# A change to a kernel

A Trainium2 kernel in raw Bass. Each change is traced through the code before it is run; then its result is given, and at the end why.

## The kernel

This version passes the check below. Parts that the changes do not touch are left out, as marked.

~~~python
from contextlib import ExitStack
import concourse.bass as bass
from concourse import mybir
ALU = mybir.AluOpType
ACT = mybir.ActivationFunctionType
AX = mybir.AxisListType
F32 = mybir.dt.float32
BF16 = mybir.dt.bfloat16
U8 = mybir.dt.uint8
F32R = mybir.dt.float32r
P = 128
B = 2
NT = 8
TPB = NT // B
# ... lines 15 to 19 left out
        self.engine, self.semaphore, self.made = engine, semaphore, 0
    def add(self, instruction):
        instruction.then_inc(self.semaphore, 1)
        self.made += 1
    def settle(self):
        self.engine.wait_ge(self.semaphore, self.made)
def build(nc, a, out):
    S = a["x"].shape[1]
    D = a["x"].shape[2]
    NC = a["ctx_1024"].shape[1]
    H0 = a["L0_xattn_Wq"].shape[1] // D
    NK = S + NC
# ... lines 32 to 35 left out
    FT = F1 // P
    SC1 = 16 ** -0.5
    HM = a["mask_Bx16xSxS2_bk1"].shape[1]
    DH = D // HM
    SC16 = float(DH) ** -0.5
    PK = 64
# ... lines 42 to 45 left out
    BK = HM // 4
# ... lines 47 to 52 left out
    with ExitStack() as ctx:
        def sb(name, shape, dt=F32):
            return ctx.enter_context(nc.sbuf_tensor(name, shape, dt))
        def sem(name):
            return ctx.enter_context(nc.semaphore(name))
        bank = ctx.enter_context(nc.psum_tensor("bank", [P, 8, 512], F32))
# ... lines 59 to 78 left out
        HI, LO = range(2)
        kvT = [sb(f"kvT_{n}", [P, B, NK + NK % 2], F32R) for n in ("hi", "lo")]
        kv_lat = [sb(f"kv_lat_{n}", [P, NT, D], F32R) for n in ("hi", "lo")]
        kv_ctx = [sb(f"kv_ctx_{n}", [NC, B, D], F32R) for n in ("hi", "lo")]
# ... lines 83 to 87 left out
        vrow, nrow = {}, 0
        for n in VROWS:
            k = vsrc[n].shape[0] // D
            vrow[n] = (nrow, k)
            nrow += k
        FIRST = 2 * H0
        vec_rows0 = sb("vec_rows0", [FIRST, D])
        vec_rows = sb("vec_rows", [nrow - FIRST, D])
        vec_cols = sb("vec_cols", [P, nrow])
        bq0_scaled = sb("bq0_scaled", [P, H0])
        bv0_wide = sb("bv0_wide", [P, 2, P])
        shared = sb("shared", [P, 4 * H0 * D + B * TPB * NK])
        wq0 = shared[:, 0:H0 * D]
        wkv0 = shared[:, H0 * D:3 * H0 * D]
        wo0 = shared[:, 3 * H0 * D:4 * H0 * D].rearrange("p (h d) -> p h d", h=H0)
        wT0 = sb("wT0", [P, 2, 3, P])
        ab0 = sb("ab0", [P, H0, 2 * P + 1])
        a_now = [sb(f"a_now_{n}", [P, P], F32R) for n in ("hi", "lo")]
        qT = [sb(f"qT_{n}", [P, B, S], F32R) for n in ("hi", "lo")]
        at = 4 * H0 * D
        prob = [shared[:, at + b * TPB * NK:at + (b + 1) * TPB * NK].rearrange("p (i k) -> p i k", i=TPB)
                for b in range(B)]
        SLOT = (0, 1, 2, 0, 1)
        probT = [sb(f"probT_{n}", [P, 3, S], F32R) for n in ("hi", "lo")]
# ... lines 112 to 135 left out
        scratch = sb("scratch", [P, 2 * HM * NC])
        gateT = scratch[0:E, 0:NT * P].rearrange("e (t p) -> e t p", t=NT)
# ... lines 138 to 152 left out
        p1T = scratch[0:NC, 0:NT * P].rearrange("k (t p) -> k t p", t=NT)
        turned = hT[:].rearrange("p a j b s -> p (a j b s)")[:, 0:B * S].rearrange("p (b s) -> p b s", b=B)
        tanh_in = scratch[:, 0:NT * D].rearrange("p (t d) -> p t d", t=NT)
        mask_at = NT * HM * NC // 2
        maskb = shared[:, 0:NT * HM * NC // 4].bitcast(U8).rearrange("p (t n) -> p t n", t=NT)
        assert NT * HM * NC // 4 <= 3 * H0 * D
# ... lines 159 to 172 stand in the diff
        va_pair = sb("va_pair", [P, 2, B, NPAIR, VW])
# ... lines 174 to 181 stand in the diff
        o16 = shared[:, 3 * mask_at // 2:3 * mask_at // 2 + NT * D].rearrange("p (t d) -> p t d", t=NT)
        def late(at, *dims):
            n = 1
            for d in dims:
                n *= d
            v = shared[:, at:at + n]
# ... lines 188 to 190 left out
        tanh_out = shared[:, at:at + 2 * S].rearrange("p (n s) -> p n s", n=2)
        silu = shared[:, at + 2 * S:at + 4 * S].rearrange("p (n s) -> p n s", n=2)
# ... lines 193 to 317 left out
        in_f2 = sem("in_f2")
        in_f3 = sem("in_f3")
        ctx_spread = sem("ctx_spread")
        kv16_in_psum = sem("kv16_in_psum")
# ... lines 322 to 327 stand in the diff
        s16_ok = sem("s16_ok")
        max16_ok = sem("max16_ok")
        p16_ok = sem("p16_ok")
        p16T_in_psum = sem("p16T_in_psum")
# ... lines 332 to 374 left out
        HALF = (NK // 2 + 3) // 4 * 4
        def chunk_keys(c):
            return P if c < TPB else NC
        def scores0(i):
            pair = bank[:, 2 * (i % 2):2 * (i % 2) + 2, :].rearrange("p b n -> p (b n)")
            return pair[:, S - HALF:S - HALF + NK]
# ... lines 381 to 398 left out
        def keep_warm(at, count):
            for _ in range(count):
                nc.tensor.matmul(bank[:, at, :].rearrange("p (n m) -> p n m", n=4), ones[:],
                                 ones[:].unsqueeze(1).to_broadcast([P, 4, P]), start=True, stop=True)
# ... lines 403 to 407 left out
        def _(sp):
# ... lines 409 to 431 left out
            for n in range(2):
                for m, name in enumerate(("Wq", "Wk", "Wv", "Wo")):
                    sp.dma_start(w16[:, n, m, :], a[f"L{n + 2}_xattn_{name}"]).then_inc(in_l16[n], 16)
                sp.dma_start(bo16[:, n, :], a[f"L{n + 2}_xattn_bo"].partition_broadcast(P)).then_inc(in_l16[n], 16)
# ... lines 436 to 448 left out
            for t in range(NT):
                b, i = t // TPB, t % TPB
                sp.dma_start(maskb[:, t, :].rearrange("p (h k) -> p h k", h=HM),
# ... lines 452 to 458 left out
        def _(pool):
# ... lines 460 to 470 left out
            for b in range(B):
                c = slice(TPB * b, TPB * (b + 1))
# ... lines 473 to 487 left out
            def stationary(h):
# ... lines 489 to 491 left out
                own.add(nc.gpsimd.tensor_copy(a_now[HI][:], ab0[:, h, 0:P]))
                own.settle()
                nc.gpsimd.tensor_tensor(a_now[LO][:], ab0[:, h, 0:P], a_now[HI][:].bitcast(F32), ALU.subtract)\
                    .then_inc(a_now_ok, 1)
            stationary(0)
            pool.wait_ge(bias0_ok, 1)
            pool.wait_ge(xn_ok, NT)
            nc.gpsimd.tensor_tensor(x[:], x[:], out_bias0[:].unsqueeze(1).to_broadcast([P, NT, D]), ALU.add)\
# ... lines 500 to 503 left out
            for tile, width, count in ((head_of_row, DH, HM), (half_of_row, PK, 2), (left_of_row, LK, LH)):
                own.add(nc.gpsimd.memset(tile[:], 1.0))
                own.settle()
                own.add(nc.gpsimd.affine_select(out=tile[:], in_=tile[:], compare_op=ALU.is_ge, fill=0.0, base=0,
                                                pattern=[[-width, count]], channel_multiplier=1))
                own.settle()
# ... lines 510 to 515 stand in the diff
            nc.gpsimd.tensor_copy(ctx_left[:], ctxT[:, :, PK:NC].unsqueeze(2).to_broadcast([P, B, LH, LK]))\
                .then_inc(ctx_spread, 1)
            nc.gpsimd.memset(va_pair[:].rearrange("p n b c w -> p (n b c w)"), 0.0).then_inc(va_cleared, 1)
            nc.gpsimd.memset(va_left[:].rearrange("p n b g w -> p (n b g w)"), 0.0).then_inc(va_cleared, 1)
            for e in range(E):
                nc.gpsimd.memset(rank[:, :, e:e + 1], float(E - e)).then_inc(rank_ok, 1)
            def inverse_root(k, batches=range(B)):
                for b in batches:
                    c = slice(TPB * b, TPB * (b + 1))
# ... lines 525 to 527 left out
            def add_bias(k, bias):
                pool.wait_ge(xn_ok, NT * (k + 1))
                nc.gpsimd.tensor_tensor(x[:], x[:], bias.unsqueeze(1).to_broadcast([P, NT, D]), ALU.add)\
# ... lines 531 to 548 left out
            def whole_weights3(m):
                pool.wait_ge(wmax_ok, 2)
                w, c = wn3[:, 4 * IT * m:4 * IT * (m + 1), :], slice(4 * IT * m, 4 * IT * (m + 1))
                own.add(nc.gpsimd.tensor_tensor(w, w, winv3[:, c].unsqueeze(2).to_broadcast([P, 4 * IT, 32]), ALU.mult))
# ... lines 553 to 557 left out
                nc.gpsimd.tensor_tensor(w, w, wscale3[:, c].unsqueeze(2).to_broadcast([P, 4 * IT, 32]), ALU.mult)\
                    .then_inc(wq3_ok, 1)
            for h in range(1, H0):
                stationary(h)
# ... lines 562 to 564 left out
                    whole_weights3(h - 4)
            def spread_kv(n):
                pool.wait_ge(kv16_ok, 3 * (n + 1))
                pool.wait_ge(va_cleared, 2)
# ... lines 569 to 577 stand in the diff
                    for hd in range(2):
                        nc.gpsimd.tensor_scalar(to_pair[:, :, hd, 0:DH], by_pair[:, :, hd, :],
                                                half_of_row[:, hd:hd + 1], None, ALU.mult).then_inc(kv16_spread, 1)
                    nc.gpsimd.tensor_copy(to_pair[:, :, :, DH], half.to_broadcast([P, NPAIR, 2]))\
                        .then_inc(kv16_spread, 1)
                    by_head = v_left[:, n, b, :].rearrange("p (c h d) -> p c h d", c=NPAIR, h=2)
                    row_of = left_of_row[:].rearrange("p (c h) -> p c h", h=2)
                    for g in range(2):
                        to_left = va_left[:, n, b, g, :].rearrange("p (c w) -> p c w", w=VW)[:, :, 0:2 * (DH + 1)]\
                            .rearrange("p c (h d) -> p c h d", h=2)
                        nc.gpsimd.tensor_tensor(to_left[:, :, :, 0:DH], by_head[:, 4 * g:4 * (g + 1), :, :],
                                                row_of.unsqueeze(3).to_broadcast([LP, 4, 2, DH]), ALU.mult)\
# ... lines 590 to 601 stand in the diff
            pool.wait_ge(pv_done, NCH * U0)
            def expert_weights(e, side):
                one = slice(e, e + 1)
                if e == 2:
                    pool.wait_ge(h_in_psum, 3 * FT)
                elif e > 2:
                    pool.wait_ge(h_in_psum, FT * B * (e - 1))
                nc.gpsimd.tensor_copy(w1_now[HI][:, side:side + 1, :], w1[:, one, :]).then_inc(w1_upper_ok, 1)
                pool.wait_ge(w1_upper_ok, e + 1)
                nc.gpsimd.tensor_tensor(w1_now[LO][:, side:side + 1, :], w1[:, one, :],
                                        w1_now[HI][:, side:side + 1, :].bitcast(F32), ALU.subtract)\
# ... lines 613 to 641 left out
        def _(pe):
            pe.wait_ge(ident_made, 1)
            pe.wait_ge(const_made, 2)
            keep_warm(5, 4)
# ... lines 646 to 657 left out
            for h in range(H0 + 1):
                if h < H0:
                    c = slice(h * D, (h + 1) * D)
                    v = slice((H0 + h) * D, (H0 + h + 1) * D)
# ... lines 662 to 667 left out
                if h == 1:
                    pe.wait_ge(in_vec0, 32)
                    nc.tensor.transpose(bank[:, 6, 0:FIRST], vec_rows0[:], ident[0:FIRST, 0:FIRST])\
# ... lines 671 to 700 left out
            def scores(u, b, i):
                first = 2 * (i % 2)
                if i == 0:
                    pe.wait_ge(q_ok, u + 1)
                wait_from(pe, prob_ok, TPB * u + i - 1)
                q = [part[:, b, i * P:(i + 1) * P] for part in qT]
                wide = NK + NK % 2
                left, right = bank[:, first, S - HALF:S], bank[:, first + 1, 0:wide - HALF]
                for stationary, moving in ((HI, HI), (HI, LO), (LO, HI)):
                    begin, end = stationary == moving, stationary == LO
                    nc.tensor.matmul(left, q[stationary], kvT[moving][:, b, 0:HALF], start=begin, stop=end)
                    last = nc.tensor.matmul(right, q[stationary], kvT[moving][:, b, HALF:wide], start=begin, stop=end)
                last.then_inc(scores_ok, 1)
# ... lines 714 to 813 left out
            def hidden_early(e, b):
# ... lines 815 to 817 left out
                for j in range(FT):
                    if e:
                        pe.wait_ge(h_ok, h_count(e - 1, j, b))
                    split_matmul(bank[:, j * B + b, :], [part[:, e, j * P:(j + 1) * P] for part in w1_now],
                                 [part[:, b, :] for part in qT]).then_inc(h_in_psum, 1)
            def hidden(e, side):
                pe.wait_ge(w1_now_ok, e + 1)
                for j in range(FT):
                    for b in range(B):
# ... lines 827 to 831 left out
                        split_matmul(bank[:, n, :], [part[:, side, j * P:(j + 1) * P] for part in w1_now],
                                     [part[:, b, :] for part in qT]).then_inc(h_in_psum, 1)
# ... lines 834 to 877 left out
            with pe.Fori(2, E // 2) as pair:
                for side in range(2):
                    hidden(pair * 2 + side, side)
                    expert_out(pair * 2 + (side - 1), 1 - side)
            expert_out(E - 1, 1)
            def result_part(b, to, stationary, weight):
                for i in range(TPB):
                    last = nc.tensor.matmul(bank[:, to, i * P:(i + 1) * P], stationary(TPB * b + i), weight,
                                            start=True, stop=True)
                last.then_inc(res_in_psum, 1)
            def residual_out(stationary, weight, ready):
                for b in range(B):
                    ready(b)
                    result_part(b, 6 + b, stationary, weight)
# ... lines 892 to 908 left out
            def global_max(j, count):
                pe.wait_ge(pmax_ok, j + 1)
                for c in range(count):
                    last = nc.tensor.matmul(bank[:, 7, c * P:(c + 1) * P], pmax[:, c:c + 1].to_broadcast([P, P]),
                                            ident[:], start=True, stop=True)
                last.then_inc(pmax_in_psum, 1)
            def attention16(n, k):
                norm_transposes(k)
                def queries_of(b):
                    pe.wait_ge(xnT_b_ok[b], k)
                    nc.tensor.matmul(bank[:, 6 + b, :], w16[:, n, WQ, :], xnT[:, b, :], start=True, stop=True)\
                        .then_inc(q16_in_psum, 1)
# ... lines 921 to 933 stand in the diff
                    pe.wait_ge(p16_ok, 2 * (m + 1))
                    if t:
                        pe.wait_ge(p16T_ok, 2 * m)
                    else:
                        pe.wait_ge(q16_ok, B * (n + 1))
                    for c in range(NPAIR):
                        last = nc.tensor.transpose(bank[:, 4 + c // 4, (c % 4) * P:(c % 4 + 1) * P],
                                                   p16[:, z, 2 * PK * c:2 * PK * (c + 1)], ident[:])
                    last.then_inc(p16T_in_psum, 1)
                    for g in range(2):
                        first = HM * PK + LP * g
# ... lines 945 to 947 left out
                def averages(t):
# ... lines 949 to 955 left out
                    for c in range(NPAIR):
                        g, rows = c // 4, slice(VW * (c % 4), VW * (c % 4 + 1))
                        last = nc.tensor.matmul(bank[rows, 7, g * P:(g + 1) * P], va_pair[:, n, b, c, :], p16T[:, c, :],
# ... lines 959 to 969 left out
                    last.then_inc(o16T_in_psum, 1)
                def output(b):
                    pe.wait_ge(o16T_ok, B * n + b + 1)
                    result_part(b, (3, 7)[b], lambda t: q16T[:, t // TPB, (t % TPB) * P:(t % TPB + 1) * P],
# ... lines 974 to 986 stand in the diff
                        keep_warm(2, 1)
                    elif t == NT - 1:
                        output(0)
                        keep_warm(2, 1)
                    else:
                        keep_warm(2, 2)
# ... lines 993 to 998 left out
                keep_warm(2, 1)
# ... lines 1000 to 1002 left out
            keep_warm(3, 2)
# ... lines 1004 to 1027 left out
            keep_warm(3, 2)
# ... lines 1029 to 1034 left out
            pe.wait_ge(kv16_ok, 6)
            for m in range(3):
                for i in range(IT):
                    r, to = rows2[i], bank[:, m, i * P:i * P + rows2[i]]
                    if m < 2:
                        nc.tensor.transpose(to, wn2[0:r, m, i * P:(i + 1) * P], ident[0:r, 0:r])
# ... lines 1041 to 1043 left out
            keep_warm(5, 3)
# ... lines 1045 to 1052 left out
            keep_warm(5, 6)
            global_max(0, 1)
            norm_transposes(5, 0)
            keep_warm(6, 1)
# ... lines 1057 to 1107 left out
        def _(act):
# ... lines 1109 to 1118 left out
            for h in range(H0 + 1):
# ... lines 1120 to 1126 left out
                if h == 0:
                    act.wait_ge(vcol_in_psum, 1)
                    nc.scalar.activation(vec_cols[:, 0:FIRST], bank[:, 6, 0:FIRST], ACT.Copy).then_inc(vcol_ok, 1)
                    nc.scalar.activation(bq0_scaled[:], bank[:, 6, 0:H0], ACT.Copy, scale=SC0).then_inc(vcol_ok, 1)
                    act.wait_ge(vcol_ok, 2)
                    act.wait_ge(const_made, 1)
                if h < H0:
                    if h >= 2:
                        act.wait_ge(bv_used, h - 1)
                    col = vrow["bv0"][0] + h
                    nc.scalar.activation(bv0_wide[:, h % 2, :], ones[:], ACT.Identity, scale=vec_cols[:, col:col + 1])\
                        .then_inc(bv_wide_ok, 1)
                if h:
                    act.wait_ge(ab_in_psum, h)
                    nc.scalar.activation(ab0[:, h - 1, :], bank[:, 2 + (h - 1) % 2, 0:2 * P + 1], ACT.Copy)\
                        .then_inc(ab_ok, 1)
                if h == H0:
                    act.wait_ge(cT_in_psum, 1)
                    cT = bank[:, 6, :].rearrange("p (n b k) -> p n b k", n=2, b=B)
                    nc.scalar.activation(kvT[HI][:, :, S:NK], cT[:, 0, :, 0:NC], ACT.Copy).then_inc(cT_ok, 1)
                    nc.scalar.activation(ctxT[:], cT[:, 1, :, 0:NC], ACT.Copy).then_inc(cT_ok, 1)
                    for b in range(B):
                        act.wait_ge(xT_in_psum, TPB * (b + 1))
                        nc.scalar.activation(kvT[HI][:, b, 0:S], bank[:, 4 + b, :], ACT.Copy).then_inc(kvT_hi_ok[b], 1)
            def query(h, b):
# ... lines 1152 to 1155 left out
                nc.scalar.activation(q_full, bank[:, 7, :], ACT.Identity,
                                     bias=ab0[:, bass.ds(h, 1), 2 * P:2 * P + 1].rearrange("p n m -> p (n m)"),
                                     scale=SC0).then_inc(q_full_ok, 1)
                act.wait_ge(q_full_ok, u + 1)
                nc.scalar.activation(qT[HI][:, b, :], q_full, ACT.Copy).then_inc(q_hi_ok, 1)
            def exponent(u, b, i):
# ... lines 1162 to 1164 left out
                nc.scalar.activation(prob[b][:, i, :], scores0(i), ACT.Exp, bias=neg_max[:, b, i:i + 1],
                                     accum_out=row_sum[:, b, i:i + 1])\
                    .then_inc(prob_ok, 1)
            def evacuate(u, b, c):
# ... lines 1169 to 1171 left out
                nc.scalar.activation(probT[HI][0:n, SLOT[c], :], bank[0:n, PT_BANK[b][c], :], ACT.Copy)\
                    .then_inc(pT_hi_ok, 1)
            def copy_u(u):
                act.wait_ge(pv_done, NCH * (u + 1))
                wait_from(act, o_in_psum, u)
                nc.scalar.activation(uT, bank[:, 6, :], ACT.Copy).then_inc(u_ok, 1)
# ... lines 1178 to 1187 left out
            def l1_products(n):
                act.wait_ge(l1_in_psum, n + 1)
                if n == 0:
                    nc.scalar.activation(l1T[:], bank[:, 0, 0:2 * P].rearrange("p (n m) -> p n m", n=2), ACT.Copy)\
                        .then_inc(l1_ok, 1)
                    nc.scalar.activation(k1T[:], bank[:, 1, 0:B * NC].rearrange("p (b k) -> p b k", b=B), ACT.Copy)\
                        .then_inc(l1_ok, 1)
                    nc.scalar.activation(v1[:], bank[0:NC, 2, 0:B * D].rearrange("p (b d) -> p b d", b=B), ACT.Copy)\
                        .then_inc(l1_ok, 1)
                elif n == 1:
                    nc.scalar.activation(kq1[:], bank[:, 3, 0:B * NC].rearrange("p (b k) -> p b k", b=B), ACT.Copy)\
                        .then_inc(l1_ok, 1)
                    nc.scalar.activation(wa1T[:], bank[:, 3, 256:256 + P], ACT.Copy).then_inc(l1_ok, 1)
                else:
                    nc.scalar.activation(waa1[:], bank[:, 0, 0:D], ACT.Copy).then_inc(l1_ok, 1)
# ... lines 1203 to 1210 stand in the diff
            run_heads(act, step)
            for c in range(NCH):
                evacuate(U0 - 1, B - 1, c)
                if c == 0:
# ... lines 1215 to 1218 left out
            def norm_copy(k):
                act.wait_ge(xT_in_psum, NT * k + TPB)
                nc.scalar.activation(xnT[:, 0, :], bank[:, 4, :], ACT.Copy).then_inc(xnT_b_ok[0], 1)
            def relu_early(e, b):
                for j in range(FT):
                    act.wait_ge(h_in_psum, 2 * FT * b + FT * e + j + 1)
                    row = vrow["L0_ffn_b1"][0] + FT * e + j
                    nc.scalar.activation(hT[:, e, j, b, :], bank[:, j * B + b, :], ACT.Relu,
                                         bias=vec_cols[:, row:row + 1]).then_inc(h_ok, 1)
            norm_copy(1)
            for b in range(B):
                act.wait_ge(xnT_b_ok[b], 1)
                nc.scalar.activation(qT[HI][:, b, :], xnT[:, b, :], ACT.Copy).then_inc(xn_hi_ok, 1)
                for e in range(2):
                    relu_early(e, b)
            def relu(e, side):
                for j in range(FT):
                    for b in range(B):
                        act.wait_ge(h_in_psum, FT * B * e + j * B + b + 1)
                        wait_from(act, y_in_psum, B * (e - 1))
                        row = vrow["L0_ffn_b1"][0] + FT * e + j
                        nc.scalar.activation(hT[:, side, j, b, :], bank[:, j * B + b, :], ACT.Relu,
                                             bias=vec_cols[:, row:row + 1]).then_inc(h_ok, 1)
            act.wait_ge(diff_ok, 1)
            nc.scalar.activation(top_exp[:], top_diff[:], ACT.Exp).then_inc(top_exp_ok, 1)
            relu(2, 0)
            act.wait_ge(gT_in_psum, 1)
            nc.scalar.activation(gateT[:].rearrange("e t p -> e (t p)"),
                                 bank[0:E, 4:6, :].rearrange("e b n -> e (b n)"), ACT.Copy).then_inc(gT_ok, 1)
            for e in range(3, E):
# ... lines 1249 to 1267 stand in the diff
                    nc.scalar.activation(q16T[:, b, :], bank[:, b, :], ACT.Identity, bias=vec_cols[:, row:row + 1])\
                        .then_inc(o16T_ok, 1)
                def averages_out(t):
                    act.wait_ge(oT16_in_psum, NT * n + t + 1)
                    nc.scalar.activation(oT16.rearrange("p g q -> p (g q)"), bank[:, 7, 0:2 * P], ACT.Copy)\
                        .then_inc(oT16_ok, 1)
                for t in range(NT + 1):
                    if t < NT:
                        m = NT * n + t
                        act.wait_ge(s16_ok, m + 1)
# ... lines 1278 to 1286 stand in the diff
                    if t == NT - 1:
                        output_copy(0)
                    if t:
                        m = NT * n + t - 1
# ... lines 1291 to 1293 left out
                        nc.scalar.activation(p16T[:, 0:NPAIR, :],
                                             bank[:, 4:6, :].rearrange("p b (c q) -> p (b c) q", c=4), ACT.Copy)\
                            .then_inc(p16T_ok, 1)
                        act.wait_ge(p16T_in_psum, 2 * m + 2)
                        nc.scalar.activation(p16T[0:LP, NPAIR:NPAIR + 2, :],
                                             bank[0:LP, 6, 0:2 * P].rearrange("p (c q) -> p c q", c=2), ACT.Copy)\
# ... lines 1300 to 1304 left out
            for b in range(B):
                act.wait_ge(s1_ok, b + 1)
                part = s1[:, TPB * b:TPB * (b + 1), :]
                nc.scalar.activation(part, part, ACT.Exp, scale=SC1).then_inc(p1_ok, 1)
            for b in range(B):
                act.wait_ge(p1T_in_psum, b + 1)
                nc.scalar.activation(p1T[:, TPB * b:TPB * (b + 1), :],
                                     bank[0:NC, 2 + b, :].rearrange("p (i q) -> p i q", i=TPB), ACT.Copy)\
# ... lines 1313 to 1321 left out
            for m in range(2):
                nc.scalar.activation(w2T[:, m, 0:I2], bank[:, m, 0:I2], ACT.Copy).then_inc(w2T_ok, 1)
            nc.scalar.activation(w2T[:, 2, 0:2 * P], bank[:, 2, 0:2 * P], ACT.Copy).then_inc(w2T_ok, 1)
            nc.scalar.activation(w2T[0:rows2[2], 2, 2 * P:3 * P], bank[0:rows2[2], 2, 2 * P:3 * P], ACT.Copy)\
                .then_inc(w2T_ok, 1)
            nc.scalar.activation(down_row[:], bank[:, 3, 0:P], ACT.Copy).then_inc(w2T_ok, 1)
            act.wait_ge(in_f2, 16 * 7)
            nc.scalar.activation(clip_sig[:], clip[:], ACT.Tanh, scale=0.5).then_inc(clip_tanh_ok, 1)
            attention16(0, 4)
            act.wait_ge(w3T_in_psum, 1)
            nc.scalar.activation(w3T, bank[:, 0:3, 0:IT * P], ACT.Copy).then_inc(w3T_ok, 1)
            act.wait_ge(xT_in_psum, NT * 5 + TPB)
            nc.scalar.activation(xqT[:, 0, :], bank[:, 4, :], ACT.Identity, bias=minus_rne[:]).then_inc(xnT_b_ok[0], 1)
            act.wait_ge(c_ok, 1)
            for b in range(B):
                for i in range(IT):
# ... lines 1338 to 1341 left out
                    nc.scalar.activation(tanh_out[0:r, n % 2, :], bank[0:r, 2 * (n % 3), :], ACT.Tanh,
                                         scale=c_gate[0:r, i:i + 1]).then_inc(gu_tanh_ok, 1)
                    nc.scalar.activation(val[0:r, i, b, :], bank[0:r, 2 * (n % 3) + 1, :], ACT.Identity,
                                         scale=c_both[0:r, i:i + 1]).then_inc(gu_up_ok, 1)
            act.wait_ge(hscale_ok, 1)
            for b in range(B):
                for i in range(IT):
                    h = val[0:rows2[i], i, b, :]
                    nc.scalar.activation(h, h, ACT.Identity, bias=plus_rne[0:rows2[i], :],
                                         scale=h_inv[0:rows2[i], :]).then_inc(h_rounded, 1)
            attention16(1, 6)
            norm_copy(7)
            for b in range(B):
                for i in range(IT):
                    n = IT * b + i
                    for m, to in enumerate((val2, val)):
                        act.wait_ge(ug_in_psum, 2 * n + m + 1)
                        nc.scalar.activation(to[:, i, b, :], bank[:, 2 * (n % 3) + m, :], ACT.Copy)\
# ... lines 1360 to 1363 left out
            nc.scalar.activation(val2[:, :, last, :], val2[:, :, last, :], ACT.Identity, bias=plus_rne[:],
                                 scale=ug_inv[:, 0:1]).then_inc(act_rounded, 1)
            for b in range(B):
                act.wait_ge(gate_int_ok, b + 1)
                nc.scalar.activation(t3[:, :, b, :], val2[:, :, b, :], ACT.Tanh, scale=half_sg[:]).then_inc(tanh3_ok, 1)
            act.wait_ge(tanh3_ok, B)
            nc.scalar.activation(t3[:, :, last, :], t3[:, :, last, :], ACT.Identity, bias=plus_rne_half[:],
                                 scale=32768.0).then_inc(act_rounded, 1)
            for b in range(B):
                nc.scalar.activation(val[:, :, b, :], val[:, :, b, :], ACT.Identity, bias=plus_rne[:],
                                     scale=ug_inv[:, 1:2]).then_inc(up_rounded, 1)
# ... lines 1375 to 1378 left out
            for n in range(2):
                act.wait_ge(ratio_ok, n + 1)
                nc.scalar.activation(t3[:, :, last, :], t3[:, :, last, :], ACT.Identity, bias=plus_rne[:],
                                     scale=ratio3[:, n:n + 1]).then_inc(act_rounded, 1)
        @block.vector
        def _(dve):
# ... lines 1385 to 1432 left out
            for b in range(B):
                c = slice(TPB * b, TPB * (b + 1))
                nc.vector.tensor_copy(kv_lat[HI][:, c, :], xn[:, c, :]).then_inc(kv_lat_ok, 1)
# ... lines 1436 to 1440 left out
            nc.vector.tensor_copy(kv_ctx[HI][:], ctx_norm[:]).then_inc(kv_lat_ok, 1)
# ... lines 1442 to 1448 left out
            for b in range(B):
                dve.wait_ge(kvT_hi_ok[b], 1)
                nc.vector.tensor_tensor(kvT[LO][:, b, 0:S], bank[:, 4 + b, :], kvT[HI][:, b, 0:S].bitcast(F32),
                                        ALU.subtract).then_inc(kvT_lo_ok[b], 1)
                if b == 0:
                    nc.vector.tensor_tensor(kvT[LO][:, :, S:NK], cT[:, 0, :, 0:NC],
                                            kvT[HI][:, :, S:NK].bitcast(F32), ALU.subtract).then_inc(cT_lo_ok, 1)
# ... lines 1456 to 1460 left out
            def evacuate(u, b, c):
                n = chunk_keys(c)
                dve.wait_ge(pT_hi_ok, NCH * u + c + 1)
                nc.vector.tensor_tensor(probT[LO][0:n, SLOT[c], :], bank[0:n, PT_BANK[b][c], :],
                                        probT[HI][0:n, SLOT[c], :].bitcast(F32), ALU.subtract).then_inc(pT_lo_ok, 1)
# ... lines 1466 to 1533 left out
            def normalise(k, b):
                dve.wait_ge(rstd_ok, B * k + b + 1)
                for t in range(TPB * b, TPB * (b + 1)):
                    nc.vector.tensor_scalar(xn[:, t, :], x[:, t, :], meanvar[:, t, 0:1], rstd[:, t:t + 1],
                                            ALU.subtract, ALU.mult).then_inc(xn_ok, 1)
# ... lines 1539 to 1589 left out
            nc.vector.tensor_tensor(top_diff[:], top[1][:], top[0][:], ALU.subtract).then_inc(diff_ok, 1)
# ... lines 1591 to 1628 left out
            for b in range(B):
                dve.wait_ge(s1_in_psum, b + 1)
                src = bank[:, b, 0:TPB * NC].rearrange("p (i k) -> p i k", i=TPB)
                own.add(nc.vector.tensor_reduce(neg_max1[:, TPB * b:TPB * (b + 1)], src, AX.X, ALU.max, negate=True))
                own.settle()
                nc.vector.tensor_tensor(batch(s1, b), src,
                                        neg_max1[:, TPB * b:TPB * (b + 1)].unsqueeze(2).to_broadcast([P, TPB, NC]),
                                        ALU.add).then_inc(s1_ok, 1)
            for b in range(B):
                dve.wait_ge(p1_ok, b + 1)
                own.add(nc.vector.tensor_reduce(sum1[:, TPB * b:TPB * (b + 1)], batch(s1, b), AX.X, ALU.add))
# ... lines 1640 to 1642 left out
            for b in range(B):
                dve.wait_ge(o1_in_psum, b + 1)
                nc.vector.tensor_tensor(turned[:, b, :].rearrange("p (c i) -> p i c", i=TPB),
                                        bank[:, 4 + b, :].rearrange("p (i c) -> p i c", i=TPB),
                                        inv1[:, TPB * b:TPB * (b + 1)].unsqueeze(2).to_broadcast([P, TPB, D]),
# ... lines 1648 to 1652 left out
            for b in range(B):
                dve.wait_ge(res_in_psum, B + b + 1)
                nc.vector.tensor_tensor(batch(tanh_in, b), bank[:, 6 + b, :].rearrange("p (i d) -> p i d", i=TPB),
                                        fbias1[:].unsqueeze(1).to_broadcast([P, TPB, D]), ALU.add)\
                    .then_inc(tanh_in_ok, 1)
            def result3(b):
                dve.wait_ge(tanh_ok, b + 1)
                nc.vector.tensor_tensor(batch(x, b), batch(tanh_in, b), batch(x, b), ALU.add).then_inc(x_done, 1)
                dve.wait_ge(x_done, B + b + 1)
# ... lines 1662 to 1677 stand in the diff
                                .then_inc(s16_taken, 1)
# ... lines 1679 to 1685 stand in the diff
                        o = bank[:, 7, 2 * P:4 * P].rearrange("p (c w) -> p c w", w=VW)[:, :, 0:2 * (DH + 1)]\
                            .rearrange("p c (h d) -> p c h d", h=2)
                        dve.wait_ge(o16_in_psum, d + 1)
                        if d >= 2:
# ... lines 1690 to 1692 left out
                        each = inv16[:, y, :].rearrange("p (c h) -> p c h", h=2).unsqueeze(3)
                        nc.vector.tensor_tensor(o16[:, t - LAG, :].rearrange("p (c h d) -> p c h d", c=NPAIR, h=2),
                                                o[:, :, :, 0:DH], each.to_broadcast([P, NPAIR, 2, DH]), ALU.mult)\
                            .then_inc(o16_ok, 1)
                        if t - LAG == NT - 2:
# ... lines 1698 to 1704 left out
            def global_max(j, count):
                dve.wait_ge(pmax_in_psum, j + 1)
                columns = bank[:, 7, 0:count * P].rearrange("p (c q) -> p c q", c=count)
                own.add(nc.vector.tensor_reduce(gmax[:, 0:count], columns, AX.X, ALU.max))
                own.settle()
                return gmax[:, 0:count]
            def scalars(to, src, s1, s2, op0, op1):
                own.add(nc.vector.tensor_scalar(to, src, s1, s2, op0, op1))
# ... lines 1713 to 1717 left out
            row_max(pmax[:, 0:1], xn[:], AX.XY).then_inc(pmax_ok, 1)
# ... lines 1719 to 1779 left out
            row_max(pmax[:, 0:1], xn[:], AX.XY).then_inc(pmax_ok, 1)
# ... lines 1781 to 1866 left out
~~~

## The check

Each version is built for the chip and then run in the instruction-level simulator with its race detector on. The run must end, and the outputs must be finite and agree with the reference within bounds. A version can fail by a data race, a semaphore race, a deadlock, NaN or inf, wrong values, a read of memory that it has not written, or a refusal by the build. The simulator fills memory that was never written with NaN and refuses most reads of bytes that still belong to an earlier tile.

## Change 1, to the kernel above

~~~diff
--- before.py
+++ after.py
@@ -159,14 +159,17 @@
         w16 = sb("w16", [P, 2, 4, D])
         WQ, WK, WV, WO = range(4)
         bo16 = sb("bo16", [P, 2, D])
-        bq16 = sb("bq16", [P, 2])
+        bk16 = sb("bk16", [P, 2])
         head_of_row = sb("head_of_row", [P, HM])
+        quad_pair = sb("quad_pair", [P, 2, 4])
+        quad_of_row = sb("quad_of_row", [P, 4])
         half_of_row = sb("half_of_row", [P, 2])
         left_of_row = sb("left_of_row", [LP, LH])
         ctx_pair = sb("ctx_pair", [P, B, 2, PK])
         ctx_left = sb("ctx_left", [P, B, LH, LK])
         k16T = sb("k16T", [P, 2, B, NC])
-        k_blocks = sb("k_blocks", [P, B, HM, NC])
+        k_quad = sb("k_quad", [P, 4, NC])
+        k_blocks = [sb(f"k_blocks_{n}", [P, B, 4, NC], F32R) for n in ("hi", "lo")]
         v_pair = wT0[:].rearrange("p s m d -> p (s m d)")[:, 0:2 * B * D].rearrange("p (n b d) -> p n b d", n=2, b=B)
         v_left = sb("v_left", [LP, 2, B, D])
         VW = 32
@@ -174,8 +177,9 @@
         va_left = sb("va_left", [LP, 2, B, 2, 4 * VW])
         oT16 = xn[:, 0:2, :]
         q16T = queries
-        s16 = scratch[:].rearrange("p (z h k) -> p z h k", z=2, h=HM)
-        neg_max16 = sb("neg_max16", [P, 2, HM])
+        s16 = [v.rearrange("p (h k) -> p h k", h=HM) for v in
+               (scratch[:, 0:HM * NC], scratch[:, HM * NC:2 * HM * NC], shared[:, mask_at:mask_at + HM * NC])]
+        neg_max16 = sb("neg_max16", [P, 3, HM])
         inv16 = sb("inv16", [P, 2, HM])
         p16 = hT[:].rearrange("p a j b s -> p (a j b s)")[:, 0:2 * HM * NC].rearrange("p (z n) -> p z n", z=2)
         p16T = w2[:].rearrange("p e j d -> p (e j) d")[:, 0:NPAIR + 2, :]
@@ -322,6 +326,7 @@
         kv16_ok = sem("kv16_ok")
         kv16_spread = sem("kv16_spread")
         q16_in_psum = sem("q16_in_psum")
+        q16_hi_ok = sem("q16_hi_ok")
         q16_ok = sem("q16_ok")
         s16_in_psum = sem("s16_in_psum")
         s16_taken = sem("s16_taken")
@@ -510,6 +515,11 @@
                 own.add(nc.gpsimd.affine_select(out=tile[:], in_=tile[:], compare_op=ALU.is_ge, fill=0.0,
                                                 base=width - 1, pattern=[[width, count]], channel_multiplier=-1))
                 own.settle()
+            own.add(nc.gpsimd.tensor_tensor(quad_pair[:], head_of_row[:, 0:8].rearrange("p (g j) -> p g j", g=2),
+                                            head_of_row[:, 8:16].rearrange("p (g j) -> p g j", g=2), ALU.add))
+            own.settle()
+            own.add(nc.gpsimd.tensor_tensor(quad_of_row[:], quad_pair[:, 0, :], quad_pair[:, 1, :], ALU.add))
+            own.settle()
             pool.wait_ge(cT_ok, 2)
             nc.gpsimd.tensor_copy(ctx_pair[:], ctxT[:, :, 0:PK].unsqueeze(2).to_broadcast([P, B, 2, PK]))\
                 .then_inc(ctx_spread, 1)
@@ -569,9 +579,14 @@
                 if n:
                     pool.wait_ge(s16_in_psum, NT)
                 for b in range(B):
-                    nc.gpsimd.tensor_tensor(k_blocks[:, b], k16T[:, n, b, :].unsqueeze(1).to_broadcast([P, HM, NC]),
-                                            head_of_row[:].unsqueeze(2).to_broadcast([P, HM, NC]), ALU.mult)\
-                        .then_inc(kv16_spread, 1)
+                    own.add(nc.gpsimd.tensor_tensor(k_quad[:], k16T[:, n, b, :].unsqueeze(1).to_broadcast([P, 4, NC]),
+                                                    quad_of_row[:].unsqueeze(2).to_broadcast([P, 4, NC]), ALU.mult))
+                    own.settle()
+                    own.add(nc.gpsimd.tensor_copy(k_blocks[HI][:, b], k_quad[:]))
+                    own.settle()
+                    own.add(nc.gpsimd.tensor_tensor(k_blocks[LO][:, b], k_quad[:], k_blocks[HI][:, b].bitcast(F32),
+                                                    ALU.subtract))
+                    own.settle()
                     half = half_of_row[:].unsqueeze(1)
                     by_pair = v_pair[:, n, b, :].rearrange("p (c h d) -> p c h d", c=NPAIR, h=2)
                     to_pair = va_pair[:, n, b, :, 0:2 * (DH + 1)].rearrange("p c (h d) -> p c h d", h=2)
@@ -590,12 +605,12 @@
                             .then_inc(kv16_spread, 1)
                         nc.gpsimd.tensor_copy(to_left[:, :, :, DH], row_of).then_inc(kv16_spread, 1)
             def less_maximum(t, n):
+                z = (NT * n + t) % 3
                 pool.wait_ge(max16_ok, NT * n + t + 1)
                 if n == 0:
-                    own.add(nc.gpsimd.tensor_scalar(neg_max16[:, t % 2, :], neg_max16[:, t % 2, :], 1e37, None, ALU.min))
+                    own.add(nc.gpsimd.tensor_scalar(neg_max16[:, z, :], neg_max16[:, z, :], 1e37, None, ALU.min))
                     own.settle()
-                nc.gpsimd.tensor_tensor(s16[:, t % 2], s16[:, t % 2],
-                                        neg_max16[:, t % 2, :].unsqueeze(2).to_broadcast([P, HM, NC]), ALU.add)\
+                nc.gpsimd.tensor_tensor(s16[z], s16[z], neg_max16[:, z, :].unsqueeze(2).to_broadcast([P, HM, NC]), ALU.add)\
                     .then_inc(s16_ok, 1)
             pool.wait_ge(in_moe, 16 * 5)
             inverse_root(1, range(1))
@@ -921,13 +936,16 @@
                 def scores(t):
                     b, m = t // TPB, NT * n + t
                     pe.wait_ge(q16_ok, B * n + b + 1)
-                    q = q16T[:, b, (t % TPB) * P:(t % TPB + 1) * P]
                     if t:
                         pe.wait_ge(s16_taken, m)
-                    for g in range(4):
-                        last = nc.tensor.matmul(bank[:, g, 0:BK * NC], q,
-                                                k_blocks[:, b, BK * g:BK * (g + 1), :].rearrange("p h k -> p (h k)"),
-                                                start=True, stop=True)
+                    for stationary, moving in ((HI, HI), (HI, LO), (LO, HI)):
+                        begin, end = stationary == moving, stationary == LO
+                        for g in range(4):
+                            rows = slice(32 * g, 32 * (g + 1))
+                            last = nc.tensor.matmul(bank[:, g, 0:BK * NC],
+                                                    qT[stationary][rows, b, (t % TPB) * P:(t % TPB + 1) * P],
+                                                    k_blocks[moving][rows, b].rearrange("p h k -> p (h k)"),
+                                                    start=begin, stop=end)
                     last.then_inc(s16_in_psum, 1)
                 def transposes(t):
                     m, z = NT * n + t, t % 2
@@ -974,13 +992,15 @@
                                 w16[:, n, WO, :])
                 queries_of(0)
                 keep_warm(4, 1)
-                pe.wait_ge(kv16_spread, 8 * B * (n + 1))
-                scores(0)
-                scores(1)
                 queries_of(1)
+                pe.wait_ge(kv16_spread, 7 * B * (n + 1))
+                for t in range(3):
+                    scores(t)
                 for t in range(NT + 1):
-                    if t + 2 < NT:
-                        scores(t + 2)
+                    if t + 3 < NT:
+                        pe.wait_ge(s16_taken, NT * n + t + 3)
+                        keep_warm(0, 1)
+                        scores(t + 3)
                     elif t == NT - 2:
                         pe.wait_ge(s16_taken, NT * (n + 1))
                         output_transposes(0)
@@ -1203,8 +1223,8 @@
             act.wait_ge(vcol_in_psum, 2)
             nc.scalar.activation(vec_cols[:, FIRST:nrow], bank[:, 1, 0:nrow - FIRST], ACT.Copy).then_inc(vcol_ok, 1)
             for n in range(2):
-                row = vrow[f"L{n + 2}_xattn_bq"][0] - FIRST
-                nc.scalar.activation(bq16[:, n:n + 1], bank[:, 1, row:row + 1], ACT.Copy, scale=SC16)\
+                row = vrow[f"L{n + 2}_xattn_bk"][0] - FIRST
+                nc.scalar.activation(bk16[:, n:n + 1], bank[:, 1, row:row + 1], ACT.Copy, scale=SC16)\
                     .then_inc(vcol_ok, 1)
             act.wait_ge(ab_ok, H0)
             query(0, 0)
@@ -1249,19 +1269,19 @@
                 relu(e, e % 2)
             def keys_values(n):
                 act.wait_ge(kv16_in_psum, n + 1)
-                row = vrow[f"L{n + 2}_xattn_bk"][0]
                 nc.scalar.activation(k16T[:, n], bank[:, 0, 0:B * NC].rearrange("p (b k) -> p b k", b=B), ACT.Identity,
-                                     bias=vec_cols[:, row:row + 1]).then_inc(kv16_ok, 1)
+                                     bias=bk16[:, n:n + 1], scale=SC16).then_inc(kv16_ok, 1)
                 nc.scalar.activation(v_pair[:, n], bank[:, 1, 0:B * D].rearrange("p (b d) -> p b d", b=B), ACT.Copy)\
                     .then_inc(kv16_ok, 1)
                 nc.scalar.activation(v_left[:, n], bank[0:LP, 1, B * D:2 * B * D].rearrange("p (b d) -> p b d", b=B),
                                      ACT.Copy).then_inc(kv16_ok, 1)
             def attention16(n, k):
                 norm_copy(k)
+                row_q = vrow[f"L{n + 2}_xattn_bq"][0]
                 for b in range(B):
                     act.wait_ge(q16_in_psum, B * n + b + 1)
-                    nc.scalar.activation(q16T[:, b, :], bank[:, 6 + b, :], ACT.Identity, bias=bq16[:, n:n + 1],
-                                         scale=SC16).then_inc(q16_ok, 1)
+                    nc.scalar.activation(qT[HI][:, b, :], bank[:, 6 + b, :], ACT.Identity,
+                                         bias=vec_cols[:, row_q:row_q + 1]).then_inc(q16_hi_ok, 1)
                 def output_copy(b):
                     row = vrow[f"L{n + 2}_xattn_bv"][0]
                     act.wait_ge(o16T_in_psum, B * n + b + 1)
@@ -1278,9 +1298,9 @@
                         if t >= 2:
                             act.wait_ge(p16T_in_psum, 2 * (m - 1))
                         pair, left = p16[:, t % 2, 0:HM * PK], p16[:, t % 2, HM * PK:HM * NC]
-                        nc.scalar.activation(pair.rearrange("p (h k) -> p h k", h=HM), s16[:, t % 2, :, 0:PK], ACT.Exp)\
+                        nc.scalar.activation(pair.rearrange("p (h k) -> p h k", h=HM), s16[m % 3][:, :, 0:PK], ACT.Exp)\
                             .then_inc(p16_ok, 1)
-                        nc.scalar.activation(left.rearrange("p (h k) -> p h k", h=HM), s16[:, t % 2, :, PK:NC], ACT.Exp)\
+                        nc.scalar.activation(left.rearrange("p (h k) -> p h k", h=HM), s16[m % 3][:, :, PK:NC], ACT.Exp)\
                             .then_inc(p16_ok, 1)
                     if t >= 2:
                         averages_out(t - 2)
@@ -1662,16 +1682,23 @@
             def attention16(n, k, result):
                 layer_norm(k, result)
                 norm_copy(k)
+                row_q = vrow[f"L{n + 2}_xattn_bq"][0]
+                for b in range(B):
+                    dve.wait_ge(q16_hi_ok, B * n + b + 1)
+                    nc.vector.scalar_tensor_tensor(out=qT[LO][:, b, :], in0=bank[:, 6 + b, :],
+                                                   scalar=vec_cols[:, row_q:row_q + 1],
+                                                   in1=qT[HI][:, b, :].bitcast(F32), op0=ALU.add, op1=ALU.subtract)\
+                        .then_inc(q16_ok, 1)
                 if n == 0:
                     dve.wait_ge(in_mask, 16 * NT)
-                LAG = 3
+                LAG = 4
                 for t in range(NT + LAG):
-                    m, z = NT * n + t, t % 2
+                    m, z = NT * n + t, (NT * n + t) % 3
                     if t < NT:
-                        scores, to = bank[:, 0:4, 0:BK * NC], s16[:, z].rearrange("p (g h) k -> p g (h k)", g=4)
+                        scores, to = bank[:, 0:4, 0:BK * NC], s16[z].rearrange("p (g h) k -> p g (h k)", g=4)
                         dve.wait_ge(s16_in_psum, m + 1)
-                        if m >= 2:
-                            dve.wait_ge(p16_ok, 2 * (m - 1))
+                        if m >= 3:
+                            dve.wait_ge(p16_ok, 2 * (m - 2))
                         if n == 0:
                             nc.vector.scalar_tensor_tensor(out=to, in0=maskb[:, t, :].rearrange("p (g n) -> p g n", g=4),
                                                            scalar=MASKED, in1=scores, op0=ALU.mult, op1=ALU.add)\
@@ -1679,7 +1706,7 @@
                         else:
                             nc.vector.tensor_copy(to, scores).then_inc(s16_taken, 1)
                         dve.wait_ge(s16_taken, m + 1)
-                        nc.vector.tensor_reduce(neg_max16[:, z, :], s16[:, z], AX.X, ALU.max, negate=True)\
+                        nc.vector.tensor_reduce(neg_max16[:, z, :], s16[z], AX.X, ALU.max, negate=True)\
                             .then_inc(max16_ok, 1)
                     if t >= LAG:
                         d, y = NT * n + t - LAG, (t - LAG) % 2
~~~

### Trace

1. Hunks in order.
 - Allocations: `bq16` becomes `bk16`; `quad_pair`, `quad_of_row` and `k_quad` are new; `k_blocks` becomes an F32R hi/lo pair [P,B,4,NC].
 - `s16` becomes three slots, two in `scratch` and one in `shared` at `mask_at`; `neg_max16` gets three rows.
 - Semaphore `q16_hi_ok` is new.
 - Pool: builds `quad_of_row`; `spread_kv` builds hi/lo blocks and no longer counts them in `kv16_spread`; `less_maximum` uses slot `m % 3`.
 - PE: `scores` is three passes of four 32-row matmuls into banks 0-3; the prologue issues three tiles; the loop issues `scores(t + 3)` behind a wait and `keep_warm(0, 1)`.
 - ACT: `bk16` evacuation, scaled keys, `qT[HI]` copy, exponent from `s16[m % 3]`.
 - DVE: `qT[LO]` and `q16_ok`, LAG 4, slots modulo 3, `p16_ok` threshold moved by one tile.

2. Sizes. HM = 16 and DH = 8 follow from D = 128; NT = 8, TPB = 4. NC is not printed, though scores of BK\*NC columns fill at most one bank. The new `k_blocks` pair holds 2\*2\*4\*NC words against the old 2\*16\*NC, and `k_quad` adds 4\*NC, so space shrinks.

3. Head mapping. `quad_pair[g,j]` is head 4g+j plus head 8+4g+j, and the second add folds g, so `quad_of_row[p,j]` is 1 where (p//8) % 4 == j. Rows 32g to 32g+31 hold heads 4g to 4g+3, so bank g, block j is head 4g+j. That is the `(g h)` order in which DVE takes them. Each Pool add is followed by `own.settle()`.

4. Are 32-row operands legal? Starts 0, 32, 64 and 96 agree on both operands. The Trainium skill (PSUM page) warns that different row tiles may not write one bank at once; here row tile g writes only bank g in all three passes. The first pass starts each bank's group and the last stops it. The moving count 4\*NC is even. All operands are F32R, written as that type by Pool, ACT or DVE.

5. Scale. Keys become SC16\*in + SC16\*bk: `bk16` is evacuated from bank 1 at row minus FIRST with SC16. Queries become in + bq from `vec_cols`. The product equals the old one.

6. Query handoff. ACT reads bank 6+b, writes `qT[HI]` and increments `q16_hi_ok`; DVE waits `B * n + b + 1`, reads the same bank with a single PSUM tensor, and increments `q16_ok`. PE `scores` waits `q16_ok` at `B * n + b + 1`, so both parts exist. Bank 6 and 7 reuse by transposes(0) waits `q16_ok, B * (n + 1)`, now after DVE's read. Closed.

7. `kv16_spread`: per b there are 2 scaled halves, 1 copy, and 2\*2 left pieces, so 7, matching `7 * B * (n + 1)`. `k_blocks` is settled on Pool before those increments in the same stream. For n = 1, `pool.wait_ge(s16_in_psum, NT)` covers the overwrite of blocks read by layer 2.

8. Slots. DVE tile m waits `p16_ok, 2 * (m - 2)`, which means tiles up to m-3 are exponentiated; slot m % 3 was last used by m-3. `neg_max16` follows the same rule. `s16[2]` spans mask_at to mask_at+16\*NC = 64\*NC to 80\*NC; `maskb` ends at 32\*NC and `o16` begins at 96\*NC. The `late` placements are left out and remain undecided.

9. Does the deeper issue deadlock? PE at trip t waits `s16_taken` for tile t+2. DVE tile t+2 needs exponents through t-1 and the lagged output d = t+1-4 = t-3. In the former code PE waited for tile t+1, behind lagged output t-3 and exponents through t-1. The dependencies are the same, so no new cycle appears.

10. PE loop, run by hand for n = 0. Prologue: tiles 0, 1, 2. Trip t = 0: 3 < 8, wait `s16_taken` 3, `keep_warm(0, 1)`, tile 3. Trip 4: 7 < 8, wait `s16_taken` 7, warm bank 0, issue tile 7 into banks 0-3. In these trips the warm matmul follows DVE's read of the preceding tile, so it is ordered.

11. Trip t = 5: `t + 3 < NT` is 8 < 8, false. `elif t == NT - 2` is 5 == 6, false. `elif t == NT - 1` is 5 == 7, false. The branch taken is `else: keep_warm(2, 2)`. With the old bound, trip 5 had 7 < 8 and issued a score tile; only trip 8 reached this `else`, after the trip 6 wait `pe.wait_ge(s16_taken, NT * (n + 1))`.

12. What does bank 2 hold at trip 5? Tile 7's scores for heads 8-11, issued in trip 4. `keep_warm(2, 2)` writes the entire 512 columns of bank 2 with `start=True`, over those scores. Is there a wait for `s16_taken` 8 in between? The branch has none; the first is in trip 6. The last wait on it in trip 4 was 7, covering tiles 0-6 only.

13. Could the trip 4 body order it indirectly? transposes(4) waits `p16_ok, 2 * 5`, which proves tile 4 exponentiated and thus tiles 0-4 taken, not tile 7. DVE takes tile 7 at its iteration 7, after the lagged output of tile 2. An output wait proving it would need `o16_ok` for tile 3, which DVE increments later in that same iteration. The remaining body of lines 993-998 is left out, but no printed wait supplies the edge.

14. Consequence. DVE's read `scores, to = bank[:, 0:4, 0:BK * NC]` of tile 7 and PE's write to bank 2 are unordered. TensorE completes its matmuls in program order, so the warm matmul follows score 7, but nothing holds it for DVE. The skill's PSUM page states that a TensorE write beside a VectorE read on one bank and quadrant collides. If PE wins outright, ones-products (128.0) replace the scores of four heads, which is also wrong data.

15. Remaining places: trip 6 waits 8 before its bank 2 warm, trips 7 and 8 come after it, so they are ordered. For n = 1 the fault recurs at trip 5.

16. Weighing. The arithmetic, query handoff, slots and counts close, with the unseen `late` regions the only open storage question. The missing order at trip 5 is structural and recurs in both layers. A race detector working by ordering should report bank 2 before any output is compared. The forecast is a data race; wrong values is second.

Verdict before the run: it fails with a data race (chance of passing: 5 in 100).

### Result

The version failed with a data race.

~~~text
PsumBankConflict: PSUM bank conflict (core 0): PE WRITE(bank) and the earlier DVE READ(bank) both use PSUM bank 2, partitions 0-31, and nothing orders them: the earlier instruction is DVE instruction #533 and engine PE is only synchronized with DVE instructions through #532.
Prior Instruction I-4528 : DVE TensorScalarPtr wait:S[p16_ok]>=10 out=[dt.float32@scratch_set+1232:[[2464, 128], [1, 1232]]] in=[dt.uint8@shared_set+8624:[[35232, 128], [1, 1232]], -300000000000000000000000000000000000000, dt.float32@bank_set:[[4096, 128], [512, 4], [1, 308]]] op0=AluOpType.mult reverse0=False op1=AluOpType.add reverse1=False apply_transpose=False is_tensor_scalar_addr=False is_scalar_tensor_tensor=True is_tensor_tensor_scan=False negate_second_output=False  update:S[s16_taken]++1
Current Instruction I-2142 :  PE Matmult out=[dt.float32@bank_set+1024:[[4096, 128], [1, 512]]] in=[dt.float32@ones_set:[[128, 128], [0, 4], [1, 128]], dt.float32@ones_set:[[128, 128], [1, 128]]] start_tensor_calc=True stop_tensor_calc=True tile_size=(128, 128) tile_position=(0, 0) 
~~~

## Trying a fix

Steps 11 and 12 found this: PE I-2142 is trip 5's `keep_warm(2, 2)`, and DVE #533 (I-4528) reads tile 7, while PE is synchronized only through #532. A repair needs `s16_taken` at `NT * (n + 1)` before that write; waiting in the `else` serves both layers.

~~~diff
--- before.py
+++ after.py
@@ -1010,4 +1010,5 @@
                         keep_warm(2, 1)
                     else:
+                        pe.wait_ge(s16_taken, NT * (n + 1))
                         keep_warm(2, 2)
                     if t:
~~~

The wait places bank 2's warm write after DVE's read of tile 7 in both layers; in trip 8 it is already met. Tile 7 needs exponents through tile 4 and lagged output 2, the relation that step 9 found for earlier trips, so a deadlock is unlikely. The third `s16` slot in `shared` may still collide with left-out `late` placements, and left-out output waits may assume the old LAG. Chance of passing: 82 in 100.

The patched version passed the check.

The run confirms that the added wait orders every printed bank 2 warm write of this loop after the take of tile 7, in both layers, without a deadlock; it was not run on a chip. The patch cures the fault and keeps the three-tile prefetch; in trip 5 that write, and what PE issues after it, now wait for the take. The trip 6 wait is now met on arrival, and the forecast's risks in `late` and LAG did not show.

## Why change 1 failed

The rule comes from the Trainium skill's PSUM page: a TensorE write and a VectorE read must not meet in one bank and quadrant. Before the change, trip 5 issued tile 7, and the `else` was first reached at trip 8, after the trip 6 wait for all takes; that order protected its warm write. The page reports collisions with wrong data on trn2, so a chip is open to harm (not run).

The trace in hindsight. The trace's forecast was right, and steps 11 and 12 decided it. Step 13 rests in part on trip 4's body, whose calls stand on left-out lines; the failing run settles that no hidden wait covers tile 7.

Step 6 is false in "Bank 6 and 7 reuse by transposes(0)": the printed transposes write banks 4 and 5, the left part read by ACT is in bank 6, and bank 7's next printed writer after the queries is `averages`. Its closure of bank 6 stands. Step 2 is loose in saying that HM follows from D: the code takes HM from the mask's shape, and only DH is computed from D and HM.

Step 15's repeat for n = 1 was not shown by the failing run, which stopped at n = 0; the wait of the patched version covers both layers. The `late` regions that step 8 left undecided raised no failure when the patched version ran.

To carry over. When a loop's prefetch distance grows, run its last trips by hand: a trip that leaves the prefetch branch may fall into an `else` whose PSUM write relied on a wait in another, now later, branch.
